# A change to a kernel

A Trainium2 kernel in Tile. Each change is traced through the code before it is run; then its result is given, and at the end why.

## The inputs

From the reference program:

~~~python
kernel_name = 'mk_gnn_ffn_d1_gnn_r8_6ff0ff'
~~~

The reference program's inputs, by name, type and shape:

~~~text
x: float32 [6250, 512]
src: int32 [100000]
dst: int32 [100000]
edge_attr_8: float32 [100000, 8]
L0_gnn_W: float32 [512, 512]
L0_gnn_b: float32 [512]
L0_gnn_w_att_src: float32 [8, 64]
L0_gnn_w_att_dst: float32 [8, 64]
L0_ffn_Wa: float32 [3, 160, 160]
L0_ffn_ba: float32 [3, 160]
L0_ffn_Ws: float32 [3, 160, 160]
L0_ffn_bs: float32 [3, 160]
~~~

## The kernel

This version passes the check below. Parts that the changes do not touch are left out, as marked.

~~~python
import math
import numpy as np
import concourse.bass as bass
import concourse.tile as tile
from concourse import mybir
from concourse.bass import ds
F32 = mybir.dt.float32
BF16 = mybir.dt.bfloat16
I32 = mybir.dt.int32
AF = mybir.ActivationFunctionType
ALU = mybir.AluOpType
AX = mybir.AxisListType
SP_ONLY = [mybir.EngineType.SP]
IN_RANGE = "edge endpoints are node numbers"
P = 128
D = 512
HEADS = 8
HD = 64
HW_ = HD + 1
ROW = HEADS * HW_
CPW = 3
WE = CPW * P
SPAN = 64
EPS = 1e-5
FAR = 99999
NEG = -1.0e30
MAGIC = 12582912.0
RANGE = 80.0
PB = 4
ACT_HEADS = 1
GBUFS = 4
# ... lines 32 to 35 left out
class Plan:
    def __init__(self, n, e):
        self.N, self.E = n, e
        self.NT = NT = -(-n // P)
        self.NP = NT * P
        self.NCH = -(-e // P)
        self.NW = -(-self.NCH // CPW)
        self.W0 = -(-self.NW // 2)
        self.NG = self.W0
# ... lines 45 to 48 left out
        self.TB = TB = min(int(node(self.W0)) // P, NT - 1)
        self.base = [0, TB * P]
        def group_of(t, s):
            w = math.sqrt(min((t + 1) * P, n) / n) * e / WE + 1.0
            return min(max(int(math.ceil(w)) - self.first[s], 0), self.NG - 1)
        self.ready = {}
        for t in range(NT):
            self.ready[t] = self.NG - 1 if t == TB else group_of(t, 0 if t < TB else 1)
        self.early = group_of(TB, 1)
        order = sorted(range(NT), key=lambda t: (self.ready[t], t == TB, t))
        sizes, k = [], NT
        for c in TAIL if NT > 2 * PB else []:
# ... lines 61 to 66 left out
        for c in sizes:
            self.batches.append(order[i : i + c])
# ... lines 69 to 71 left out
    def heads_after(self, g):
        return min(g + 1, self.NG - 1)
    def ring_windows(self, g):
        out = []
        for k in range(P):
            h = g - ((g - k // 2) % (P // 2))
            s = k % 2
            out.append(self.first[s] + h if 0 <= h < self.count[s] else -1)
        return out
def host_arrays(plan, x, src, dst, attr, W, b, wsrc, wdst, Wa, ba, Ws, bs):
    c = np.ascontiguousarray
    f = np.float32
    N, E, NT, NP, NCH, NW = plan.N, plan.E, plan.NT, plan.NP, plan.NCH, plan.NW
    A = {}
    xp = np.zeros((NP, D), f)
    xp[:N] = x
    A["x"] = xp
    xq = xp.reshape(P, NT, 4, P)
    A["xT"] = c(xq.transpose(1, 3, 2, 0)).reshape(NT, P, 4 * P)
    ep = NCH * P
    sp = np.zeros(ep, np.int32)
    sp[:E] = src
    dp = np.full(ep, FAR, np.int32)
    dp[:E] = dst
    dn = np.full(ep, FAR, np.int32)
    dn[: E - 1] = dst[1:]
    ap = np.zeros((ep, HEADS), f)
    ap[:E] = attr
    cho = []
    for g in range(plan.NG):
        for k in range(2):
            for q in range(CPW):
                ch = (plan.first[k] + g) * CPW + q
                cho.append(ch if g < plan.count[k] and ch < NCH else -1)
    cho = np.array(cho)
    good = cho >= 0
    NC = len(cho)
    def chunks(a, fill):
        o = np.full((NC,) + a.shape[1:], fill, a.dtype)
        o[good] = a[cho[good]]
        return o
    A["src_l"] = c(chunks(sp.reshape(NCH, P), 0).T)
    A["dst_l"] = c(chunks(dp.reshape(NCH, P), FAR).T)
    A["dnx_l"] = c(chunks(dn.reshape(NCH, P), FAR).T)
    A["attr_l"] = c(chunks(ap.reshape(NCH, P, HEADS), 0).transpose(1, 0, 2)).reshape(P, NC * HEADS)
    A["src_e"] = c(sp.reshape(NCH, P, 1))
    A["dst_e"] = c(dp.reshape(NCH, P, 1))
    A["attr_e"] = c(ap.reshape(NCH, P, HEADS))
    lo = np.zeros(NW + 1, np.int32)
    lo[:NW] = dp[0 : NW * WE : WE][:NW]
    lo[0] = 0
    lo[NW] = N - 1
    dw = np.full((NW, WE), FAR, np.int32)
    dw.reshape(-1)[:ep] = dp
    NWB = plan.NWB = -(-2 * plan.NG // P)
    dr = np.full((NWB * P, WE), FAR, np.int32)
    lc = np.zeros((NWB * P,), np.int32)
    LW = plan.LW = 4 * -(-(2 * plan.NG) // 4)
    lr = np.full((1, LW), N - 1, np.int32)
    ln = np.full((1, LW), N - 1, np.int32)
    for w in range(NW):
        g, k = plan.group(w)
        dr[2 * g + k] = dw[w]
        lc[2 * g + k] = lo[w]
        lr[0, 2 * g + k] = lo[w]
        ln[0, 2 * g + k] = lo[w + 1]
# ... lines 138 to 143 stand in the diff
        h = plan.heads_after(g)
        for k, w in enumerate(plan.ring_windows(h)):
            if w >= 0:
                lq[k, col] = lo[w]
        w = plan.first[s] + min(g + 1, plan.count[s])
        above.append((lo[w] if w < NW else FAR, (t + 1) * P))
        w = plan.first[s] + h - P // 2
        if w >= plan.first[s]:
            below.append((lo[w], t * P))
    for t in range(NT):
        if t == plan.TB:
            h = plan.heads_after(plan.ready[t])
            w = h - P // 2
            for k, w_ in enumerate(plan.ring_windows(h)):
                if w_ >= 0 and w_ < plan.W0:
                    lq[k, t] = lo[w_]
            if w >= 0:
                below.append((lo[w], t * P))
        else:
            tile_case(t, t, plan.ready[t], 0 if t < plan.TB else 1)
    tile_case(NT, plan.TB, plan.early, 1)
    above.append((lo[plan.W0], plan.TB * P))
    below.append((lo[plan.W0], (plan.TB + 1) * P))
    A["lo_q"] = lq
    nr = max(len(above), len(below))
    ready = np.zeros((1, 2, nr), np.int32)
    need = np.zeros((1, 2, nr), f)
    ready[0, 0], need[0, 0] = FAR, 0
    ready[0, 1], need[0, 1] = 0, FAR
    for k, l in enumerate((above, below)):
        for q, (a, b_) in enumerate(l):
            ready[0, k, q], need[0, k, q] = a, b_
    A["ready"] = ready.reshape(1, 2 * nr)
    A["need"] = need.reshape(1, 2 * nr)
    A["W"] = c(W)
    A["vec"] = c(np.stack([b, wsrc.reshape(-1), wdst.reshape(-1)]).reshape(1, 3 * D))
    feat_rows = [(0, 2), (1, 3)]
    l0 = np.zeros((P, 5 * P), f)
    l1 = np.zeros((P, 2 * P + 2 * 32 + 5 * P), f)
    l2 = np.zeros((P, 4 * 32 + P), f)
    b0 = np.zeros((P, 5), f)
    b1 = np.zeros((P, 5), f)
    b2 = np.zeros((P, 1), f)
    pick = np.zeros((P, 8), f)
    o = 0
    lcol = 2 * P + 64
    for k, (Wt, bt) in enumerate(((Wa, ba), (Ws, bs))):
        l1[:, k * P : (k + 1) * P] = Wt[1][:P, :P].T
        l1[:, 2 * P + 32 * k : 2 * P + 32 * (k + 1)] = Wt[1][P:, :P].T
        for p in range(2):
            q = 2 * k + p
            for col, row in ((0, feat_rows[p][0]), (1, feat_rows[p][1]), (35, 4), (36, 5)):
                l0[row, q * P : (q + 1) * P] = Wt[0][:P, col]
                l0[row, 4 * P + 32 * q : 4 * P + 32 * (q + 1)] = Wt[0][P:, col]
# ... lines 198 to 201 left out
            l1[32 * q : 32 * q + 32, lcol + q * P : lcol + (q + 1) * P] = Wt[1][:P, P:].T
            l1[32 * q : 32 * q + 32, lcol + 4 * P + 32 * q : lcol + 4 * P + 32 * (q + 1)] = Wt[1][P:, P:].T
            for r in ((100,), (100, 101))[p]:
                l2[:, 32 * q + r - 100] = Wt[2][r, :P]
                l2[32 * q : 32 * q + 32, 4 * 32 + 32 * q + r - 100] = Wt[2][r, P:]
                b2[32 * q + r - 100, 0] = bt[2][r]
                pick[32 * q + r - 100, 3 * k + (0 if p == 0 else r - 99)] = 1
    A["l0"], A["l1"], A["l2"], A["fb0"], A["fb1"], A["fb2"] = l0, l1, l2, b0, b1, b2
    K = np.zeros((P, 128 + 64 + 1 + 64 + 16 + 128 + 8), f)
    K[:, 0:128] = np.arange(128)
    K[:, 128:192] = (np.arange(64) + 1) % 64
    K[:, 192] = np.arange(128) % 64
    K[:, 193:257] = np.tile(16 - np.arange(16), 4)
    K[:, 257:273] = np.arange(16) + 1
    K[:, 273:401] = np.eye(128)
    K[:, 401:409] = pick
    A["const"] = K
    return A
def bc(ap, shape):
    return ap.to_broadcast(shape)
def rsqrt_steps(nc, pool, v, n, out):
    i = pool.tile([P, n], I32, name="rs_i")
    t = pool.tile([P, n], F32, name="rs_t")
    yield "V", 0.07
    nc.vector.tensor_scalar(i, v.bitcast(I32), 1, None, op0=ALU.logical_shift_right)
    yield "V", 0.07
    nc.vector.tensor_scalar(i, i, -1.0, float(0x5F3759DF), op0=ALU.mult, op1=ALU.add)
    y = i.bitcast(F32)
    for k in range(3):
        yield "V", 0.07
        nc.vector.tensor_tensor(out=t, in0=y, in1=y, op=ALU.mult)
        yield "V", 0.07
        nc.vector.scalar_tensor_tensor(t, t, -0.5, v, op0=ALU.mult, op1=ALU.mult)
        yield "V", 0.07
        nc.vector.scalar_tensor_tensor(out, t, 1.5, y, op0=ALU.add, op1=ALU.mult)
        y = out
def run_all(steps):
    for _ in steps:
        pass
class Filler:
    def __init__(self):
        self.waiting = {1: [], 2: []}
        self.active = {1: None, 2: None}
    def add(self, stage, make):
        self.waiting[stage].append(make)
    def idle(self):
        return not any(self.waiting.values()) and not any(self.active.values())
    def _advance(self, stage, t):
        a = self.active[stage]
        try:
            a[1] = next(a[0])
            a[2] = t
        except StopIteration as e:
            if DEBUG: print("stage", stage, "done at it", t / 6.25, "waiting", {k: len(v) for k, v in self.waiting.items()})
            self.active[stage] = None
            if e.value is not None:
                self.waiting[stage + 1].append(e.value)
    def pump(self):
        for engine in "VPAS":
            self.slot(engine, 0.0, 1e9, True)
    def slot(self, engine, t, budget, anyhow=False):
        used = 0.0
        for stage in (2, 1):
            while used < budget:
                if self.active[stage] is None:
                    behind = len(self.waiting[2]) + (self.active[2] is not None)
                    if not self.waiting[stage] or (stage == 1 and behind > 1):
                        break
                    self.active[stage] = [self.waiting[stage].pop(0)(), None, 0.0]
                    self._advance(stage, t)
                    if self.active[stage] is None:
                        continue
                steps, (eng, dur, *free), done = self.active[stage]
                if eng != engine or (done > t + used and not free and not anyhow):
                    break
# ... lines 277 to 283 stand in the diff
    PSUM = bass.MemoryType.PSUM
    dram = tc.alloc_tile_pool(name="dram", bufs=1, space=bass.MemoryType.DRAM)
    cp = tc.alloc_tile_pool(name="cp", bufs=1)
    T = dram.tile([NP, ROW], F32, name="T")
    EDM = dram.tile([2 * NP + SPAN, 48], BF16, name="EDM")
    AGG = [dram.tile([NP + P, ROW], F32, name="AGG0"), dram.tile([NP + P, ROW], F32, name="AGG1")]
    ks = cp.tile([P, 409], F32, name="ks")
    nc.sync.dma_start(ks, const)
    iota = ks[:, 0:128]
    cmap = ks[:, 128:192]
    pmod = ks[:, 192:193]
    c16 = ks[:, 193:257]
    i16 = ks[:, 257:273]
    ident = ks[:, 273:401]
# ... lines 298 to 315 stand in the diff
    q0 = cp.tile([P, 5], F32, name="q0")
# ... lines 317 to 436 stand in the diff
        nc.vector.tensor_reduce(out=mm[:, 8:16], in_=esv, axis=AX.X, op=ALU.min)
        nc.vector.tensor_scalar(mm[:, 8:16], mm[:, 8:16], -1.0, None, op0=ALU.mult)
        pm = nq.tile([P, D], F32, name="pq")
        nc.tensor.transpose(pm[:16, :P], mm, ident)
        mc = n1.tile([16, 1], F32, name="mc")
        nc.vector.tensor_reduce(out=mc, in_=pm[:16, :P], axis=AX.X, op=ALU.max)
        mcb = n1.tile([16, P], F32, name="mcb")
        nc.vector.tensor_scalar(mcb, ones[:16, :], mc, None, op0=ALU.mult)
# ... lines 445 to 466 stand in the diff
        stats = p1.tile([P, nt, 2], F32, name="st2")
        X2 = p1.tile([P, nt, 112], F32, name="X2")
        yield "V", 0.1
        nc.vector.tensor_scalar(rs, agv[:, :, :, HD], 1e-37, None, op0=ALU.max)
        yield "V", 0.27
        nc.vector.reciprocal(rs, rs)
        def scale(i):
            nc.vector.tensor_tensor(out=agv[:, i, :, 0:HD], in0=agv[:, i, :, 0:HD], in1=bc(rs[:, i, :, None], [P, HEADS, HD]), op=ALU.mult)
        def add(i):
            xv_ = xs[:, i, :].rearrange("p (h d) -> p h d", h=HEADS)
            nc.vector.tensor_tensor(out=xv_, in0=xv_, in1=agv[:, i, :, 0:HD], op=ALU.add)
        st = [None] * nt
        def stat(i):
            st[i] = p1.tile([P, 6], F32, name=f"bn{i}")
            nc.vector.bn_stats(st[i], xs[:, i, :])
        def aggr(i):
            nc.vector.bn_aggr(stats[:, i, :], st[i])
        stages = (scale, add, stat, aggr)
        for k in range(nt + 3):
            for q in (3, 2, 1, 0):
                if 0 <= k - q < nt:
                    yield "V", (0.07 if q == 3 else 0.6), FREE
                    stages[q](k - q)
        var = p1.tile([P, nt], F32, name="var2")
        rstd = p1.tile([P, nt], F32, name="rstd2")
        nmr = p1.tile([P, nt], F32, name="nmr")
        sc = p1.tile([P, nt], F32, name="sc")
        yield "V", 0.07
        nc.vector.tensor_scalar(var, stats[:, :, 1], EPS, None, op0=ALU.add)
        yield from rsqrt_steps(nc, p1, var, nt, rstd)
        yield "V", 0.07
        nc.vector.scalar_tensor_tensor(nmr, stats[:, :, 0], -1.0, rstd, op0=ALU.mult, op1=ALU.mult)
        yield "V", 0.07, FREE
        nc.vector.tensor_scalar(sc, rstd, 1.0, None, op0=ALU.add)
        for i in range(nt):
            yield ("A", 0.37, FREE) if i else ("A", 0.37)
            nc.scalar.activation(X2[:, i, 0:107], xs[:, i, 0:107], AF.Identity, bias=nmr[:, i : i + 1], scale=rstd[:, i : i + 1])
        for i in range(nt):
            yield "A", 0.71, FREE
            nc.scalar.activation(xs[:, i, :], xs[:, i, :], AF.Identity, bias=nmr[:, i : i + 1], scale=sc[:, i : i + 1])
        V = p1.tile([P, nt, 4, 16], F32, name="V")
        mx = p1.tile([P, nt, 4], F32, name="mx")
        ft = p1.tile([P, nt, 8], F32, name="ft")
        gk = p1.tile([P, nt, 3], F32, name="gk")
# ... lines 511 to 513 left out
        nc.vector.scalar_tensor_tensor(V.rearrange("p t a b -> p t (a b)"), X2[:, :, 16:80], 0.5, bc(c16[:, None, :], [P, nt, 64]),
                                       op0=ALU.is_gt, op1=ALU.mult)
        yield "V", 0.07, FREE
        nc.vector.tensor_scalar(gk, X2[:, :, 0:3], 0.5, None, op0=ALU.is_gt)
        yield "V", 0.34, FREE
        nc.vector.tensor_reduce(out=mx, in_=V, axis=AX.X, op=ALU.max)
        yield "V", 0.08, FREE
        nc.vector.tensor_tensor(out=mk, in0=gk[:, :, 1:3], in1=bc(gk[:, :, 0:1], [P, nt, 2]), op=ALU.mult)
        yield "V", 0.08, FREE
        nc.vector.tensor_scalar(ft[:, :, 0:4], mx, 0.0, 16.0, op0=ALU.is_gt, op1=ALU.mult)
        yield "V", 0.08, FREE
        nc.vector.tensor_tensor(out=ac, in0=mk[:, :, 1:2], in1=gk[:, :, 1:2], op=ALU.mult)
        yield "V", 0.08, FREE
        nc.vector.tensor_tensor(out=ft[:, :, 0:4], in0=ft[:, :, 0:4], in1=mx, op=ALU.subtract)
        yield "V", 0.08, FREE
        nc.vector.tensor_tensor(out=mk[:, :, 1:2], in0=mk[:, :, 1:2], in1=ac, op=ALU.subtract)
# ... lines 530 to 532 left out
        nc.vector.tensor_tensor(out=ac, in0=mk[:, :, 0:1], in1=mk[:, :, 1:2], op=ALU.add)
        yield "P", 0.21 * nt
        pf = pp.tile([P, D], F32, name="pf")
        for i in range(nt):
            nc.tensor.transpose(pf[:6, i * P : (i + 1) * P], ft[:, i, 0:6], ident)
        yield "A", 0.55
        nc.scalar.activation(F[:6, : nt * P], pf[:6, : nt * P], AF.Copy)
        return mk, ac
    def ffn(nt, p1, hp, pp, F, mk, ac, O, store):
# ... lines 542 to 546 left out
        def first(q):
            ps[q] = pp.tile([P, D], F32, name="pg")
            nc.tensor.matmul(ps[q][:, :n], w0[:, q * P : (q + 1) * P], F[:, :n], start=True, stop=True)
        def second(q):
            p_ = ps[q] = pp.tile([P, D], F32, name="pg")
            lcol = 2 * P + 64
            if q < 4:
                k = q // 2
                nc.tensor.matmul(p_[:, :n], w1[:, k * P : (k + 1) * P], H0[:, q, :], start=True, stop=False)
                nc.tensor.matmul(p_[:, :n], w1[:, lcol + q * P : lcol + (q + 1) * P], H0[:, 4, :], start=False, stop=True)
            else:
                nc.tensor.matmul(p_[:, :n], w1[:, lcol + 4 * P : lcol + 5 * P], H0[:, 4, :], start=True, stop=False, skip_group_check=True)
                for c in range(4):
                    k = c // 2
                    nc.tensor.matmul(p_[32 * c : 32 * c + 32, :n], w1[:, 2 * P + 32 * k : 2 * P + 32 * (k + 1)], H0[:, c, :],
                                     start=False, stop=True, tile_position=(0, 32 * c), skip_group_check=True)
        for mm, H, qb, cost in ((first, H0, q0, us), (second, H1, q1, 2 * us)):
            for pair in ((0, 1), (2, 3), (4,)):
# ... lines 565 to 567 left out
                for q in pair:
                    yield ("A", nt / 4 * 0.57, FREE) if q % 2 else ("A", nt / 4 * 0.57)
                    nc.scalar.activation(H[:, q, :], ps[q][:, :n], AF.Relu, bias=qb[:, q : q + 1])
        yield "P", 2 * us
        py = pp.tile([P, D], F32, name="pg")
        nc.tensor.matmul(py[:, :n], w2[:, P : 2 * P], H1[:, 4, :], start=True, stop=False, skip_group_check=True)
        for c in range(4):
            nc.tensor.matmul(py[32 * c : 32 * c + 32, :n], w2[:, 32 * c : 32 * c + 32], H1[:, c, :], start=False, stop=True,
                             tile_position=(0, 32 * c), skip_group_check=True)
        yt = p1.tile([P, n], F32, name="yt")
        yield "A", nt / 4 * 0.57
        nc.scalar.activation(yt, py[:, :n], AF.Identity, bias=q2)
        pz = pp.tile([P, D], F32, name="pg")
# ... lines 581 to 588 left out
        nc.vector.tensor_tensor(out=y, in0=pzv[:, :, 0:3], in1=bc(mk[:, :, 0:1], [P, nt, 3]), op=ALU.mult)
        yield "V", 0.08, FREE
        nc.vector.tensor_tensor(out=y2, in0=pzv[:, :, 3:6], in1=bc(mk[:, :, 1:2], [P, nt, 3]), op=ALU.mult)
        yield "V", 0.08
        nc.vector.tensor_tensor(out=y, in0=y, in1=y2, op=ALU.add)
# ... lines 594 to 596 left out
        nc.vector.scalar_tensor_tensor(y, y, 0.5, bc(ac, [P, nt, 3]), op0=ALU.is_gt, op1=ALU.mult)
        yield "V", 0.08, FREE
        nc.vector.tensor_scalar(y2, y2, MAGIC, None, op0=ALU.add)
        yield "V", 0.08, FREE
        nc.vector.tensor_tensor(out=O[:, :, 160:161], in0=O[:, :, 160:161], in1=y[:, :, 2:3], op=ALU.add)
        yield "V", 0.08, FREE
        nc.vector.tensor_scalar(y2, y2, MAGIC - 1.0, None, op0=ALU.subtract)
        yield "V", 0.08
        nc.vector.tensor_tensor(out=y2, in0=y2, in1=bc(ac, [P, nt, 3]), op=ALU.mult)
        yield "V", 0.2
        nc.vector.tensor_tensor(out=oh, in0=bc(y2[:, :, 0:2, None], [P, nt, 2, 16]), in1=bc(i16[:, None, None, :], [P, nt, 2, 16]), op=ALU.is_equal)
        yield "V", 0.2
        nc.vector.scalar_tensor_tensor(O[:, :, 128:160], oh.rearrange("p t a b -> p t (a b)"), 2.0, O[:, :, 128:160], op0=ALU.mult, op1=ALU.add)
        yield "S", 0.5
        store()
    with tc.tile_pool(name="gp", bufs=GBUFS) as gp, tc.tile_pool(name="sp2", bufs=2) as sp2, tc.tile_pool(name="ep", bufs=1) as ep, \
            tc.tile_pool(name="fp", bufs=1) as fp, tc.tile_pool(name="f2", bufs=2) as f2, tc.tile_pool(name="hp", bufs=1) as hp, \
            tc.tile_pool(name="pA", bufs=1, space=PSUM) as pA, tc.tile_pool(name="pL", bufs=1, space=PSUM) as pL, \
            tc.tile_pool(name="pH", bufs=2, space=PSUM) as pH, tc.tile_pool(name="pF", bufs=1, space=PSUM) as pF, \
            tc.tile_pool(name="pG", bufs=2, space=PSUM) as pG, tc.manual_schedule():
# ... lines 617 to 619 left out
        for r in range(2):
            t_ = ep.tile([P, PB * P], F32, name=f"F{r}")
            nc.vector.memset(t_, 0.0)
            FF.append(t_)
        NR = 5
        EB = []
        for r in range(NR):
            eb = ep.tile([P, 2, 48], BF16, name=f"eb{r}")
            nc.vector.memset(eb, 0.0)
            EB.append(eb)
        LX = pL.tile([P, D], F32, name="LX")
        L = LX[:, 0:WE]
        X = LX[:, WE : WE + CPW * 32].rearrange("p (c w k) -> p c w k", w=2, k=16)
        H2 = ROW // 2
        HV = HEADS - ACT_HEADS
        lo_vals = {}
        class Group:
            def __init__(self, g):
                self.g, self.c0 = g, g * 2 * CPW
                self.per = []
                for k in range(2):
                    w = plan.first[k] + g
                    self.per.append(min(CPW, NCH - w * CPW) if g < plan.count[k] else 0)
                self.nw = 2 if self.per[1] else 1
                self.whole = self.per == [CPW, CPW]
            def gather(self):
                self.G = gp.tile([P, 2 * CPW, ROW], F32, name="G")
                self.Gv = self.G.rearrange("p (w c) (h d) -> p w c h d", w=2, h=HEADS)
                for w in range(2):
                    for j in range(self.per[w]):
                        c = self.c0 + w * CPW + j
                        nc.gpsimd.indirect_dma_start(out=self.G[:, w * CPW + j, :], out_offset=None, in_=T[:, :],
                                                     in_offset=bass.IndirectOffsetOnAxis(ap=src_sb[:, c : c + 1], axis=0))
            def edm(self):
                g = self.g
                if g % 2 == 0:
                    _, rv = nc.values_load_multi_w_load_instructions(
                        lreg[0:1, 2 * g : 2 * g + 4], engines=SP_ONLY, min_val=0, max_val=NP - 1,
# ... lines 658 to 660 left out
                for w in range(self.nw):
                    nc.sync.dma_start(EB[g % NR][64 * w : 64 * w + 64, w, :], EDM[ds(lo_vals[2 * g + w] + plan.base[w], SPAN), :])
            def spread(self):
                blk, k = divmod(2 * self.g, P)
                for w in range(2):
                    nc.tensor.matmul(L[64 * w : 64 * w + 64, :], bc(idb[:, k + w : k + w + 1], [P, 64]), drow[:, blk, :],
# ... lines 667 to 670 left out
            def expand(self):
                eb = EB[self.g % NR]
                for c in range(CPW):
                    for part in range(3):
                        nc.tensor.matmul(X[:, c], self.ST[:, c * P : (c + 1) * P], eb[:, :, 16 * part : 16 * part + 16],
                                         start=(part == 0), stop=(part == 2))
            def parts(self):
                if self.whole:
                    return [(slice(0, 2), slice(0, CPW))]
                return [(slice(w, w + 1), slice(0, n)) for w, n in enumerate(self.per) if n]
            def scores(self, k):
                if k == 0:
                    self.Z = sp2.tile([P, 2, CPW, HEADS], F32, name="Z")
                Xv = X.rearrange("p c w k -> p w c k")
                for w, c in self.parts():
                    Z = self.Z[:, w, c, :]
                    if k == 0:
                        nc.vector.tensor_tensor(out=Z, in0=self.Gv[:, w, c, :, HD], in1=Xv[:, w, c, 0:8], op=ALU.add)
                    elif k == 1:
                        nc.vector.scalar_tensor_tensor(Z, Z, 0.2, Z, op0=ALU.mult, op1=ALU.max)
                    elif k == 2:
                        nc.vector.tensor_tensor(out=Z, in0=Z, in1=Xv[:, w, c, 8:16], op=ALU.subtract)
                    else:
                        nc.vector.tensor_scalar(Z, Z, 0.0, None, op0=ALU.min)
            def exps(self):
                for w, c in self.parts():
                    nc.scalar.activation(self.Gv[:, w, c, :, HD], self.Z[:, w, c, :], AF.Exp)
            def weights(self):
                c0 = self.c0
                self.Wt = sp2.tile([P, 2, CPW, HEADS], F32, name="Wt")
                at = attr_sb[:, c0 * HEADS : (c0 + 2 * CPW) * HEADS].rearrange("p (w c h) -> p w c h", w=2, h=HEADS)
                for w, c in self.parts():
                    nc.vector.tensor_tensor(out=self.Wt[:, w, c, :], in0=self.Gv[:, w, c, :, HD], in1=at[:, w, c, :], op=ALU.mult)
            def select_edges(self):
                c0 = self.c0
                self.S = sp2.tile([P, 2 * CPW, SPAN], F32, name="S")
                nc.vector.tensor_tensor(out=self.S, in0=bc(dloc[:, c0 : c0 + 6, None], [P, 6, SPAN]), in1=bc(cmap[:, None, :], [P, 6, SPAN]),
                                        op=ALU.is_equal)
            def messages(self, engine, w):
# ... lines 710 to 713 left out
                if engine == "V":
                    nc.vector.tensor_tensor(out=G[:, :n, 0:HV, 0:HD], in0=G[:, :n, 0:HV, 0:HD],
                                            in1=bc(Wt[:, :n, 0:HV, None], [P, n, HV, HD]), op=ALU.mult)
                else:
                    for j in range(n):
                        for h in range(HV, HEADS):
                            nc.scalar.activation(G[:, j, h, 0:HD], G[:, j, h, 0:HD], AF.Copy, scale=Wt[:, j, h : h + 1])
            def sums(self):
                self.A = pA.tile([P, 2, 512], F32, name="A")
                for c in range(CPW):
                    for h in range(2):
                        for w in range(self.nw):
                            if c < self.per[w]:
                                nc.tensor.matmul(self.A[64 * w : 64 * w + 64, h, :H2], self.S[:, 3 * w + c, :],
                                                 self.G[:, 3 * w + c, H2 * h : H2 * h + H2], start=(c == 0), stop=(c == self.per[w] - 1),
                                                 tile_position=(0, 64 * w), skip_group_check=True)
            def evacuate(self):
                self.R = sp2.tile([P, 2, H2], F32, name="R")
                k = 64 * self.nw
                nc.scalar.activation(self.R[:k], self.A[:k, :, :H2], AF.Copy)
            def write(self):
                g, Rf = self.g, self.R.rearrange("p a b -> p (a b)")
                for w in range(self.nw):
                    k = SPAN if (w, g) != (0, NG - 1) else SPAN - 1
                    nc.sync.dma_start(AGG[w][ds(lo_vals[2 * g + w] + 1, k), :], Rf[64 * w : 64 * w + k, :])
# ... lines 739 to 743 left out
        class Batch:
            def __init__(self, bi):
# ... lines 746 to 748 left out
                self.xs = f2.tile([P, self.nt, D], F32, name="xs", bufs=3)
                self.done = [False, False]
            def load(self, i):
                t = self.ts[i]
                k = 0 if t <= TB else 1
                r = t * P - plan.base[k]
                nc.sync.dma_start(self.ag[:, i, :], AGG[k][r : r + P, :])
                nc.sync.dma_start(self.xs[:, i, :], x[t * P : (t + 1) * P, :])
            def steps(self):
                F = FF[self.bi % 2]
                mk, ac = yield from residual(self.nt, fp, f2, pF, self.ag, self.xs, F)
                self.done[0] = True
                return lambda: self.more(F, mk, ac)
            def more(self, F, mk, ac):
# ... lines 763 to 765 left out
                yield from ffn(self.nt, fp, hp, pG, F, mk, ac, self.xs, store)
                self.done[1] = True
        class Heads:
            def __init__(self, dest, col, t, bi):
                self.dest, self.col, self.t, self.bi = dest, col, t, bi
            def pick(self):
                self.Q = f2.tile([P, P], F32, name="Q", bufs=4)
                nc.vector.tensor_scalar(self.Q, iota, float(self.t * P), loq[:, self.col : self.col + 1], op0=ALU.add, op1=ALU.is_equal)
            def mm(self):
                self.pq = [pH.tile([P, D], F32, name="ph") for _ in range(2)]
                for h in range(2):
                    nc.tensor.matmul(self.pq[h][:, :H2], self.Q, ring[:, h * H2 : (h + 1) * H2], start=True, stop=True)
            def add(self):
                for h in range(2):
                    a = self.dest[:, h * H2 : (h + 1) * H2]
                    nc.vector.tensor_tensor(out=a, in0=a, in1=self.pq[h][:, :H2], op=ALU.add)
        both = ep.tile([P, ROW], F32, name="both")
        groups = [Group(g) for g in range(NG)]
        def at(g, stage, *a):
            if 0 <= g < NG:
# ... lines 786 to 804 left out
        IT = 6.25
        g = -1
        while g < NG + 3 or not fill.idle():
            g += 1
            t0 = g * IT
            over = g > NG
# ... lines 811 to 877 left out
    with tc.If(flag > 0):
        with tc.tile_pool(name="s1", bufs=1) as s1, tc.tile_pool(name="sP", bufs=1, space=PSUM) as sP, \
                tc.tile_pool(name="sF", bufs=2, space=PSUM) as sF:
            base = s1.tile([P, 1], F32, name="base")
            nc.vector.memset(base, 0.0)
            def edge_scores(j):
# ... lines 884 to 905 left out
                pt = sP.tile([P, D], F32, name="spt")
# ... lines 907 to 964 left out
    plan = Plan(arrs[0].shape[0], arrs[1].shape[0])
# ... lines 966 to 977 left out
~~~

## The check

Each version is built for the chip and then run in the instruction-level simulator with its race detector on. The run must end, and the outputs must be finite and agree with the reference within bounds. A version can fail by a data race, a semaphore race, a deadlock, NaN or inf, wrong values, a read of memory that it has not written, or a refusal by the build. The simulator fills memory that was never written with NaN and refuses most reads of bytes that still belong to an earlier tile. Tile gives a tile its slot at its first write; tiles of one tag take their slots in the order in which the code first writes them, while other ready work may be reordered; a deadlock over slots is found when the kernel is built.

## Change 1, to the kernel above

~~~diff
--- before.py
+++ after.py
@@ -138,6 +138,10 @@
     A["dst_w"] = c(dr.reshape(NWB, P, WE).transpose(1, 0, 2)).reshape(P, NWB * WE)
     A["lo_c"] = c(lc.reshape(NWB, P).T)
     A["lo_r"], A["lon_r"] = lr, ln
+    cv = np.zeros((1, LW), np.int32)
+    for k, rows in ((0, (plan.TB + 1) * P), (1, (NT - plan.TB) * P)):
+        cv[0, k : 2 * plan.NG : 2] = np.minimum(SPAN * np.arange(plan.NG), rows - SPAN)
+    A["cov"] = cv
     lq = np.full((P, NT + 1), -1, np.int32)
     above, below = [], []
     def tile_case(col, t, g, s):
@@ -277,7 +281,7 @@
                 used += dur
                 self._advance(stage, max(done if free else 0.0, t + used + 0.12))
 def program(tc, plan, x, xT, src_l, dst_l, dnx_l, attr_l, src_e, dst_e, attr_e, dst_w, lo_r, lon_r,
-            lo_c, lo_q, ready, need, W, vec, l0, l1, l2, fb0, fb1, fb2, const, out):
+            cov, lo_c, lo_q, ready, need, W, vec, l0, l1, l2, fb0, fb1, fb2, const, out):
     nc = tc.nc
     N, NT, NP, NCH, NG, NWB = plan.N, plan.NT, plan.NP, plan.NCH, plan.NG, plan.NWB
     NC, LW, TB = 2 * CPW * NG, plan.LW, plan.TB
@@ -298,18 +302,17 @@
     pick = ks[:, 401:409]
     src_sb = cp.tile([P, NC], I32, name="src_sb")
     attr_sb = cp.tile([P, NC * HEADS], F32, name="attr_sb")
-    loi = cp.tile([1, LW], I32, name="loi")
     lreg = cp.tile([1, LW], I32, name="lreg")
     dloc = cp.tile([P, NC], F32, name="dloc")
     drow = cp.tile([P, NWB, WE], BF16, name="drow")
     loq = cp.tile([P, NT + 1], F32, name="loq")
     idb = cp.tile([P, P], BF16, name="idb")
-    nc.vector.tensor_copy(idb, ident)
     bad = cp.tile([1, 8], F32, name="bad")
-    nc.vector.memset(bad, 0.0)
     ones = cp.tile([P, P], F32, name="ones")
-    nc.vector.memset(ones, 1.0)
     mxb = cp.tile([P, 16], F32, name="mxb")
+    ES = cp.tile([P, NT, HEADS], F32, name="ES")
+    EV = cp.tile([P, NT, 16], F32, name="EV")
+    E3 = cp.tile([P, NT, 3, 16], BF16, name="E3")
     w0 = cp.tile([P, 5 * P], F32, name="w0")
     w1 = cp.tile([P, 2 * P + 64 + 5 * P], F32, name="w1")
     w2 = cp.tile([P, 2 * P], F32, name="w2")
@@ -317,120 +320,184 @@
     q1 = cp.tile([P, 5], F32, name="q1")
     q2 = cp.tile([P, 1], F32, name="q2")
     with tc.tile_pool(name="n1", bufs=1) as n1, tc.tile_pool(name="n2", bufs=2) as n2, \
-            tc.tile_pool(name="n3", bufs=3) as n3, tc.tile_pool(name="np", bufs=3, space=PSUM) as npp, \
-            tc.tile_pool(name="nq", bufs=2, space=PSUM) as nq:
-        vb = n1.tile([P, 3 * D], F32, name="vb")
-        nc.scalar.dma_start(vb, vec.to_broadcast([P, 3 * D]))
-        WT = n1.tile([P, 4, D], F32, name="WT")
-        for oc in range(4):
-            wt = n2.tile([P, D], F32, name="wt")
-            nc.sync.dma_start(wt, W[oc * P : (oc + 1) * P, :])
-            ms = n2.tile([P, 1], F32, name="ms")
-            nc.vector.tensor_reduce(out=ms, in_=wt, axis=AX.X, op=ALU.add)
-            nc.vector.tensor_scalar(ms, ms, 1.0 / D, None, op0=ALU.mult)
-            nc.vector.tensor_scalar(wt, wt, ms, None, op0=ALU.subtract)
-            pt = npp.tile([P, D], F32, name="pt")
-            for kc in range(4):
-                nc.tensor.transpose(pt[:, kc * P : (kc + 1) * P], wt[:, kc * P : (kc + 1) * P], ident)
-            nc.scalar.activation(WT[:, :, oc * P : (oc + 1) * P], pt.rearrange("p (k o) -> p k o", k=4), AF.Copy)
-        ES = n1.tile([P, NT, HEADS], F32, name="ES")
-        EV = n1.tile([P, NT, 16], F32, name="EV")
+            tc.tile_pool(name="n3", bufs=3) as n3, tc.tile_pool(name="n4", bufs=4) as n4, \
+            tc.tile_pool(name="np", bufs=4, space=PSUM) as npp, \
+            tc.tile_pool(name="nq", bufs=1, space=PSUM) as nq, tc.manual_schedule():
         xv = x.rearrange("(p t) d -> p t d", t=NT)
         Tv = T.rearrange("(p t) d -> p t d", t=NT)
-        NB = 7
-        for t0 in range(0, NT, NB):
-            nb = min(NB, NT - t0)
-            stats = n2.tile([P, NB, 2], F32, name="stats")
-            for i in range(nb):
-                xr = n3.tile([P, D], F32, name="xr")
-                nc.scalar.dma_start(xr, xv[:, t0 + i, :])
-                st = n2.tile([P, 6], F32, name="bn_st")
-                nc.vector.bn_stats(st, xr)
-                nc.vector.bn_aggr(stats[:, i, :], st)
-            var = n2.tile([P, NB], F32, name="var")
-            nc.vector.tensor_scalar(var[:, :nb], stats[:, :nb, 1], EPS, None, op0=ALU.add)
-            rstd = n2.tile([P, NB], F32, name="rstd")
-            run_all(rsqrt_steps(nc, n2, var[:, :nb], nb, rstd[:, :nb]))
-            for i in range(nb):
-                t = t0 + i
-                xt = n3.tile([P, D], F32, name="xt")
-                nc.sync.dma_start(xt, xT[t])
-                ph = npp.tile([P, D], F32, name="pt")
-                for kc in range(4):
-                    nc.tensor.matmul(ph, xt[:, kc * P : (kc + 1) * P], WT[:, kc, :], start=(kc == 0), stop=(kc == 3))
-                u = n2.tile([P, D], F32, name="u")
-                nc.vector.scalar_tensor_tensor(u, ph, rstd[:, i : i + 1], vb[:, 0:D], op0=ALU.mult, op1=ALU.add)
-                tr = n3.tile([P, HEADS, HW_], F32, name="tr")
-                uv = u.rearrange("p (h d) -> p h d", h=HEADS)
-                hv = tr[:, :, 0:HD]
-                nc.vector.scalar_tensor_tensor(hv, uv, 0.2, uv, op0=ALU.mult, op1=ALU.max)
-                for k in range(2):
-                    m = n2.tile([P, HEADS, HD], F32, name=f"m{k}")
-                    wv = vb[:, (k + 1) * D : (k + 2) * D].rearrange("p (h d) -> p h d", h=HEADS)
-                    nc.gpsimd.tensor_tensor(out=m, in0=hv, in1=wv, op=ALU.mult)
-                    o = ES[:, t, :] if k == 0 else EV[:, t, 0:HEADS]
-                    nc.vector.tensor_reduce(out=o, in_=m, axis=AX.X, op=ALU.add)
-                nc.scalar.activation(tr[:, :, HD : HW_], ES[:, t, :, None], AF.Copy)
-                nc.sync.dma_start(Tv[:, t, :], tr.rearrange("p h d -> p (h d)"))
+        RB = 7
+        LEAD = RB + 1
+        xr, xt, pt, tr, m01 = {}, {}, {}, {}, {}
+        nm = n1.tile([P, NT], F32, name="nm")
+        ssq = n1.tile([P, NT], F32, name="ssq")
+        rstd = n1.tile([P, NT], F32, name="rstd")
+        waste = n1.tile([P, D], F32, name="waste")
+        def load_x(t):
+            if t < NT:
+                xr[t] = n4.tile([P, D], F32, name="xr")
+                nc.scalar.dma_start(xr[t], xv[:, t, :])
+        def load_xT(t):
+            if t < NT:
+                xt[t] = n4.tile([P, D], F32, name="xt")
+                nc.sync.dma_start(xt[t], xT[t])
+        def stats(t):
+            if t < NT:
+                nc.scalar.activation(waste, xr[t], AF.Copy, scale=-1.0 / D, accum_out=nm[:, t : t + 1])
+                nc.scalar.activation(waste, xr[t], AF.Square, bias=nm[:, t : t + 1], accum_out=ssq[:, t : t + 1])
+        def rstd_steps(t0):
+            n = min(RB, NT - t0)
+            var = n2.tile([P, RB], F32, name="var")
+            yield "V", 0.07
+            nc.vector.tensor_scalar(var[:, :n], ssq[:, t0 : t0 + n], 1.0 / D, EPS, op0=ALU.mult, op1=ALU.add)
+            yield from rsqrt_steps(nc, n2, var[:, :n], n, rstd[:, t0 : t0 + n])
+        wts, pw = [], []
+        for oc in range(4):
+            wt = n4.tile([P, D], F32, name="wt")
+            nc.sync.dma_start(wt, W[oc * P : (oc + 1) * P, :])
+            wts.append(wt)
+        for t in range(4):
+            load_x(t)
+        for t in range(4):
+            load_xT(t)
+        vb = n1.tile([P, 3 * D], F32, name="vb")
+        nc.sync.dma_start(vb, vec.to_broadcast([P, 3 * D]))
+        nc.vector.memset(bad, 0.0)
+        nc.vector.memset(ones, 1.0)
         zr = n1.tile([P, ROW], F32, name="zr")
-        nc.vector.memset(zr, 0.0)
-        for k, tiles in ((0, TB + 1), (1, NT - TB)):
-            for t in range(tiles):
-                nc.scalar.dma_start(AGG[k][t * P : (t + 1) * P, :], zr)
-        nc.scalar.dma_start(loi, lo_r)
-        nc.scalar.dma_start(src_sb, src_l)
+        nc.gpsimd.memset(zr, 0.0)
+        z = n1.tile([P, 48], BF16, name="z")
+        nc.gpsimd.memset(z, 0.0)
+        nc.vector.tensor_copy(idb, ident)
+        WT = n1.tile([P, 4, D], F32, name="WT")
+        ms = n1.tile([P, 4], F32, name="ms")
+        for oc in range(4):
+            wt = wts[oc]
+            nc.scalar.activation(waste, wt, AF.Copy, scale=-1.0 / D, accum_out=ms[:, oc : oc + 1])
+            nc.vector.tensor_scalar(wt, wt, ms[:, oc : oc + 1], None, op0=ALU.add)
+            p_ = npp.tile([P, D], F32, name="pt")
+            for kc in range(4):
+                nc.tensor.transpose(p_[:, kc * P : (kc + 1) * P], wt[:, kc * P : (kc + 1) * P], ident)
+            nc.vector.tensor_copy(WT[:, :, oc * P : (oc + 1) * P], p_.rearrange("p (k o) -> p k o", k=4))
+        for t in range(LEAD):
+            stats(t)
+            load_x(t + 4)
+        run_all(rstd_steps(0))
+        loi = n1.tile([1, LW], I32, name="loi")
+        lon = n1.tile([1, LW], I32, name="lon")
+        cvi = n1.tile([1, LW], I32, name="cvi")
         ti = n1.tile([P, NC], I32, name="ti")
         tj = n1.tile([P, NC], I32, name="tj")
-        nc.scalar.dma_start(ti, dst_l)
-        nc.scalar.dma_start(tj, dnx_l)
         lob = n1.tile([P, LW], I32, name="lob")
-        nc.scalar.dma_start(lob, lo_r.to_broadcast([P, LW]))
         dw = n1.tile([P, NWB, WE], I32, name="dw")
-        nc.scalar.dma_start(dw, dst_w.rearrange("p (b e) -> p b e", b=NWB))
         lci = n1.tile([P, NWB], I32, name="lci")
-        nc.scalar.dma_start(lci, lo_c)
         lqi = n1.tile([P, NT + 1], I32, name="lqi")
-        nc.scalar.dma_start(lqi, lo_q)
-        nc.sync.dma_start(attr_sb, attr_l)
-        nc.scalar.dma_start(w0, l0)
-        nc.scalar.dma_start(w1, l1)
-        nc.scalar.dma_start(w2, l2)
-        nc.scalar.dma_start(q0, fb0)
-        nc.scalar.dma_start(q1, fb1)
-        nc.scalar.dma_start(q2, fb2)
-        nc.vector.tensor_tensor(
-            out=dloc.rearrange("p (w c) -> p w c", c=CPW), in0=ti.rearrange("p (w c) -> p w c", c=CPW),
-            in1=bc(lob[:, : 2 * NG, None], [P, 2 * NG, CPW]), op=ALU.subtract)
-        lcf = n1.tile([P, NWB], F32, name="lcf")
-        nc.vector.tensor_copy(lcf, lci)
-        for blk in range(NWB):
-            nc.vector.tensor_scalar(drow[:, blk, :], dw[:, blk, :], lcf[:, blk : blk + 1], None, op0=ALU.subtract)
-        nc.vector.tensor_copy(loq, lqi)
-        lv, lrv = (a.rearrange("p (g k) -> p g k", k=2) for a in (loi, lreg))
-        nc.vector.tensor_scalar(lrv[:, :, 0:1], lv[:, :, 0:1], (TB + 1) * P - 1, None, op0=ALU.min)
-        nc.vector.tensor_scalar(lrv[:, :, 1:2], lv[:, :, 1:2], plan.base[1], 0, op0=ALU.subtract, op1=ALU.max)
-        v = n1.tile([P, NC], F32, name="v")
-        nc.vector.tensor_tensor(out=v, in0=tj, in1=ti, op=ALU.is_lt)
-        vs = n1.tile([P, 1], F32, name="vs")
-        nc.vector.tensor_reduce(out=vs, in_=v, axis=AX.X, op=ALU.add)
-        pv = nq.tile([P, D], F32, name="pq")
-        nc.tensor.matmul(pv[0:1, 0:1], vs, ones[:, 0:1], start=True, stop=True)
-        nc.vector.tensor_copy(bad[:, 0:1], pv[0:1, 0:1])
-        lon = n1.tile([1, LW], I32, name="lon")
-        nc.scalar.dma_start(lon, lon_r)
-        sp = n1.tile([1, LW], F32, name="sp")
-        nc.vector.tensor_tensor(out=sp, in0=lon, in1=loi, op=ALU.subtract)
-        nc.vector.tensor_scalar(sp, sp, SPAN - 0.5, None, op0=ALU.is_gt)
-        nc.vector.tensor_reduce(out=bad[:, 1:2], in_=sp, axis=AX.X, op=ALU.add)
         nr = ready.shape[1] // 2
         rd = n1.tile([1, 2, nr], I32, name="rd")
         nd = n1.tile([1, 2, nr], F32, name="nd")
-        nc.scalar.dma_start(rd, ready.rearrange("a (k n) -> a k n", k=2))
-        nc.scalar.dma_start(nd, need.rearrange("a (k n) -> a k n", k=2))
+        lcf = n1.tile([P, NWB], F32, name="lcf")
+        v = n1.tile([P, NC], F32, name="v")
+        vs = n1.tile([P, 1], F32, name="vs")
+        sp = n1.tile([1, LW], F32, name="sp")
         df = n1.tile([1, 2, nr], F32, name="df")
-        nc.vector.tensor_tensor(out=df[:, 0, :], in0=rd[:, 0, :], in1=nd[:, 0, :], op=ALU.is_lt)
-        nc.vector.tensor_tensor(out=df[:, 1, :], in0=rd[:, 1, :], in1=nd[:, 1, :], op=ALU.is_ge)
-        nc.vector.tensor_reduce(out=bad[:, 2:3], in_=df.rearrange("p k n -> p (k n)"), axis=AX.X, op=ALU.add)
+        bx = n1.tile([1, 2], F32, name="bx")
+        cf = n1.tile([1, LW], F32, name="cf")
+        aux = [
+            (loi, lo_r), (lon, lon_r), (cvi, cov), (rd, ready.rearrange("a (k n) -> a k n", k=2)),
+            (nd, need.rearrange("a (k n) -> a k n", k=2)), (ti, dst_l), (tj, dnx_l), (lob, lo_r.to_broadcast([P, LW])),
+            (dw, dst_w.rearrange("p (b e) -> p b e", b=NWB)), (lci, lo_c), (lqi, lo_q), (src_sb, src_l), (attr_sb, attr_l),
+            (w0, l0), (w1, l1), (w2, l2), (q0, fb0), (q1, fb1), (q2, fb2), (EDM[NP : NP + SPAN, :], z[:SPAN, :]),
+        ]
+        for k, rows in ((0, (0, TB * P)), (1, (0, (NT - 1 - TB) * P))):
+            for r in sorted(set(rows)):
+                aux.append((AGG[k][r : r + P, :], zr))
+        def index_steps():
+            yield
+            nc.vector.tensor_tensor(out=sp, in0=lon, in1=loi, op=ALU.subtract)
+            nc.vector.tensor_scalar(sp, sp, SPAN - 0.5, None, op0=ALU.is_gt)
+            yield
+            nc.vector.tensor_reduce(out=bad[:, 1:2], in_=sp, axis=AX.X, op=ALU.add)
+            nc.vector.tensor_tensor(out=df[:, 0, :], in0=rd[:, 0, :], in1=nd[:, 0, :], op=ALU.is_lt)
+            nc.vector.tensor_tensor(out=df[:, 1, :], in0=rd[:, 1, :], in1=nd[:, 1, :], op=ALU.is_ge)
+            yield
+            nc.vector.tensor_reduce(out=bad[:, 2:3], in_=df.rearrange("p k n -> p (k n)"), axis=AX.X, op=ALU.add)
+            yield
+            nc.vector.tensor_tensor(out=v, in0=tj, in1=ti, op=ALU.is_lt)
+            yield
+            nc.vector.tensor_reduce(out=vs, in_=v, axis=AX.X, op=ALU.add)
+            pv = nq.tile([P, D], F32, name="pq")
+            nc.tensor.matmul(pv[0:1, 0:1], vs, ones[:, 0:1], start=True, stop=True)
+            yield
+            nc.vector.tensor_copy(bad[:, 0:1], pv[0:1, 0:1])
+            nc.vector.tensor_tensor(
+                out=dloc.rearrange("p (w c) -> p w c", c=CPW), in0=ti.rearrange("p (w c) -> p w c", c=CPW),
+                in1=bc(lob[:, : 2 * NG, None], [P, 2 * NG, CPW]), op=ALU.subtract)
+            yield
+            nc.vector.tensor_reduce(out=bx[:, 0:1], in_=bad[:, 0:3], axis=AX.X, op=ALU.add)
+            nc.vector.tensor_copy(lcf, lci)
+            nc.vector.tensor_scalar(bx[:, 1:2], bx[:, 0:1], 1.0, None, op0=ALU.min)
+            for blk in range(NWB):
+                yield
+                nc.vector.tensor_scalar(drow[:, blk, :], dw[:, blk, :], lcf[:, blk : blk + 1], None, op0=ALU.subtract)
+            nc.vector.tensor_copy(loq, lqi)
+            yield
+            lv, lrv = (a.rearrange("p (g k) -> p g k", k=2) for a in (loi, sp))
+            nc.vector.tensor_scalar(lrv[:, :, 0:1], lv[:, :, 0:1], (TB + 1) * P - 1, None, op0=ALU.min)
+            nc.vector.tensor_scalar(lrv[:, :, 1:2], lv[:, :, 1:2], plan.base[1], 0, op0=ALU.subtract, op1=ALU.max)
+            yield
+            nc.vector.tensor_tensor(out=cf, in0=cvi, in1=sp, op=ALU.subtract)
+            yield
+            nc.vector.scalar_tensor_tensor(lreg, cf, bx[:, 1:2], sp, op0=ALU.mult, op1=ALU.add)
+        work = index_steps()
+        chain = iter(())
+        for t in range(NT + 3):
+            load_x(t + LEAD + 4)
+            if t + 4 < NT:
+                load_xT(t + 4)
+            if t >= 2:
+                for _ in range(2):
+                    if aux:
+                        o, i_ = aux.pop(0)
+                        nc.sync.dma_start(o, i_)
+            if t < NT:
+                pt[t] = npp.tile([P, D], F32, name="pt")
+                for kc in range(4):
+                    nc.tensor.matmul(pt[t], xt[t][:, kc * P : (kc + 1) * P], WT[:, kc, :], start=(kc == 0), stop=(kc == 3))
+            stats(t + LEAD)
+            if (t + 1) % RB == 0 and t + 1 < NT:
+                chain = rstd_steps(t + 1)
+            next(chain, None)
+            next(chain, None)
+            k = t - 1
+            if 0 <= k < NT:
+                u = n2.tile([P, D], F32, name="u")
+                nc.vector.scalar_tensor_tensor(u, pt[k], rstd[:, k : k + 1], vb[:, 0:D], op0=ALU.mult, op1=ALU.add)
+                next(chain, None)
+                tr[k] = n4.tile([P, HEADS, HW_], F32, name="tr")
+                uv = u.rearrange("p (h d) -> p h d", h=HEADS)
+            j = t - 2
+            red = [(tr[j][:, :, HD], m01[j][0]), (EV[:, j, 0:HEADS], m01[j][1])] if 0 <= j < NT else []
+            if red:
+                nc.vector.tensor_reduce(out=red[0][0], in_=red[0][1], axis=AX.X, op=ALU.add)
+                next(chain, None)
+            if 0 <= k < NT:
+                nc.vector.scalar_tensor_tensor(tr[k][:, :, 0:HD], uv, 0.2, uv, op0=ALU.mult, op1=ALU.max)
+                next(chain, None)
+                m01[k] = []
+                for q in range(2):
+                    m = n2.tile([P, HEADS, HD], F32, name=f"m{q}")
+                    wv = vb[:, (q + 1) * D : (q + 2) * D].rearrange("p (h d) -> p h d", h=HEADS)
+                    nc.gpsimd.tensor_tensor(out=m, in0=tr[k][:, :, 0:HD], in1=wv, op=ALU.mult)
+                    m01[k].append(m)
+            if red:
+                nc.sync.dma_start(Tv[:, j, :], tr[j].rearrange("p h d -> p (h d)"))
+                nc.vector.tensor_reduce(out=red[1][0], in_=red[1][1], axis=AX.X, op=ALU.add)
+                next(chain, None)
+                nc.scalar.activation(ES[:, j, :, None], tr[j][:, :, HD : HW_], AF.Copy)
+            if t >= 8 and (t % 2 == 0 or t > 30):
+                next(work, None)
+            next(chain, None)
+        run_all(work)
+        assert not aux
         mm = n1.tile([P, 16], F32, name="mm")
         esv = ES.rearrange("p t h -> p h t")
         nc.vector.tensor_reduce(out=mm[:, 0:8], in_=esv, axis=AX.X, op=ALU.max)
@@ -445,22 +512,18 @@
         pb = nq.tile([P, D], F32, name="pq")
         nc.tensor.matmul(pb[:, 0:16], mcb, ident[:16, :16], start=True, stop=True)
         nc.vector.tensor_copy(mxb, pb[:, 0:16])
-        sr = n1.tile([1, 8], F32, name="sr")
-        nc.vector.tensor_tensor(out=sr, in0=mxb[0:1, 0:8], in1=mxb[0:1, 8:16], op=ALU.add)
-        nc.vector.tensor_scalar(sr, sr, RANGE, None, op0=ALU.is_le)
-        nc.vector.tensor_scalar(sr, sr, -1.0, 1.0, op0=ALU.mult, op1=ALU.add)
-        nc.vector.tensor_reduce(out=bad[:, 3:4], in_=sr, axis=AX.X, op=ALU.add)
-        nc.vector.tensor_tensor(out=EV[:, :, 8:16], in0=EV[:, :, 0:8], in1=bc(mxb[:, None, 0:8], [P, NT, 8]), op=ALU.add)
-        nc.vector.scalar_tensor_tensor(EV[:, :, 8:16], EV[:, :, 8:16], 0.2, EV[:, :, 8:16], op0=ALU.mult, op1=ALU.max)
-        E3 = n1.tile([P, NT, 3, 16], BF16, name="E3")
-        for k in range(3):
-            nc.vector.tensor_copy(E3[:, :, k, :], EV)
-            if k < 2:
-                nc.vector.tensor_tensor(out=EV, in0=EV, in1=E3[:, :, k, :], op=ALU.subtract)
-        nc.sync.dma_start(EDM[0:NP, :].rearrange("(p t) c -> p t c", t=NT), E3.rearrange("p t k c -> p t (k c)"))
-        z = n1.tile([P, 48], BF16, name="z")
-        nc.vector.memset(z, 0.0)
-        nc.sync.dma_start(EDM[NP : NP + SPAN, :], z[:SPAN, :])
+    nc.vector.tensor_tensor(out=EV[:, :, 8:16], in0=EV[:, :, 0:8], in1=bc(mxb[:, None, 0:8], [P, NT, 8]), op=ALU.add)
+    nc.vector.scalar_tensor_tensor(EV[:, :, 8:16], EV[:, :, 8:16], 0.2, EV[:, :, 8:16], op0=ALU.mult, op1=ALU.max)
+    for k in range(3):
+        nc.vector.tensor_copy(E3[:, :, k, :], EV)
+        if k < 2:
+            nc.vector.tensor_tensor(out=EV, in0=EV, in1=E3[:, :, k, :], op=ALU.subtract)
+    nc.sync.dma_start(EDM[0:NP, :].rearrange("(p t) c -> p t c", t=NT), E3.rearrange("p t k c -> p t (k c)"))
+    sr = cp.tile([1, 8], F32, name="sr")
+    nc.vector.tensor_tensor(out=sr, in0=mxb[0:1, 0:8], in1=mxb[0:1, 8:16], op=ALU.add)
+    nc.vector.tensor_scalar(sr, sr, RANGE, None, op0=ALU.is_le)
+    nc.vector.tensor_scalar(sr, sr, -1.0, 1.0, op0=ALU.mult, op1=ALU.add)
+    nc.vector.tensor_reduce(out=bad[:, 3:4], in_=sr, axis=AX.X, op=ALU.add)
     def residual(nt, p1, p2, pp, ag, xs, F):
         agv = ag.rearrange("p t (h d) -> p t h d", h=HEADS)
         rs = p1.tile([P, nt, HEADS], F32, name="rs")
~~~

### Trace

1. Hunks in order.
- Host: a new array `cov` of shape (1, LW).
- `program` takes `cov`.
- Constants: `loi` leaves `cp`; `ES`, `EV`, `E3` enter it; the `idb`, `bad`, `ones` writes move.
- Node phase: rewritten under `tc.manual_schedule()`. New pool `n4` has 4 slots per tag (`xr`, `xt`, `wt`, `tr`). `np` grows from 3 to 4 banks and `nq` drops to 1. Statistics move to ScalarE. AGG zeroing shrinks to edge tiles. The index work becomes a generator, and `lreg` is built from `sp`, `cf`, `bx`.
- Tail: the EV, E3, EDM and `bad[:, 3:4]` work moves out of the pools.

2. `cov`. Does a window leave AGG? The largest entry is `rows - SPAN`. The write starts at that value +1 and takes 64 rows, so it ends at rows + 1, inside NP + P. The EDM read from such a start stays inside 2·NP + SPAN.

3. Moved constants. `ones` and `bad` are set by VectorE before their first uses in `index_steps`. `idb` is copied after `ks` arrives. `loi` now lives in `n1`, and every printed read of it is inside that pool. The added `cp` bytes per partition are NT·(32 + 64 + 96); the total cannot be formed, because some tiles of the pools are unseen.

4. Statistics. `nm` sums x·(−1/D), which is −mean. `Square` with bias `nm` gives the sum of (x−mean)². `ssq`/D + EPS is therefore the variance input. Weights add −mean, matching the removed subtraction. `waste` is rewritten only by ScalarE and never read. Both bias and `accum_out` are [P, 1] SBUF columns, which ScalarE accepts.

5. The rstd chain. `rstd_steps(0)` covers columns 0 to 6, after stats 0 to 7. At t=6 `stats(14)` is traced before `rstd_steps(7)`, so inputs 7 to 13 exist. The generator has 12 yields and needs 13 `next` calls to finish. Iterations t=6 and t=7 give seven each, 14 in all. Column 7 is first read at t=8, so the value exists. The final group uses n = NT − t0 and reads no unwritten column.

6. The `tr` and `m` pipeline. At t the code handles k=t−1 and j=t−2. `m0` and `m1` have two slots: tile j+1 is written while j is reduced, and j+2 reuses a slot after j's reduction. `tr[j]` column HD is reduced before the T store, and `0:HD` was written one trip earlier. With `range(NT + 3)`, j reaches NT−1, so all of `ES` and `EV[:, :, 0:HEADS]` is filled.

7. Matmul banks. Four `pt` banks plus one `pq` is five of eight. The output of `pt[t]` is 512 fp32, one bank; it is consumed one trip later, and `start` is given at kc=0.

8. Index order. `aux` holds 20 items plus at most four zeroing stores, two per trip from t=2, finished by t=13. The first work `next`, at t=8, does nothing. At t=10 `lon` and `loi` are read, issued at t=2. `ti`, `tj` go at t=4 and t=5, `lob` at t=5, `dw` at t=6, all before their traced reads.

9. AGG rows no longer zeroed. Could a middle row stay NaN? A window writes `lo + 1` to `lo + 64`. On the ordinary path the next start is less than 64 rows away, so rows join; ends fall in the zeroed first and last tiles. If `bad` is set, `bx[:, 1:2]` becomes 1 and `lreg` becomes `cov`. The branch `If(flag > 0)` is mostly left out.

10. `xr` slots. Do four suffice? Before the loop, loads 0 to 3 are issued. `for t in range(LEAD): stats(t); load_x(t + 4)` with LEAD 8 then reads 0 to 7 and loads 4 to 11. Tiles 8, 9, 10 and 11 now fill all four slots, unread.

11. Loop trip t=0 begins with `load_x(t + LEAD + 4)`, which is `load_x(12)`. Its first write needs the slot of `xr[8]`. That slot is free only after both activations of `stats(8)`, written later in the same trip as `stats(t + LEAD)`. The load is `nc.scalar.dma_start`, and `stats` is `nc.scalar.activation`. Both are on the Activation queue. The Trainium skill states that a semaphore wait for a DMA happens on the issuing sequencer before dispatch, and that ScalarE's queue is strict FIFO. In written order the load waits on an instruction behind it.

12. Compare `load_xT(t + 4)`. At t=0 it asks for a fifth `xt` slot before the matmul reads `xt[0]`. The wait sits on the SP queue while the reader is TensorE, so per-engine written order still lets it advance: `xt[0]` is already loaded and the `WT` copies depend only on earlier work. The same look-ahead is harmless there and circular for `xr`.

13. Can `stats(8)` pass in front of `load_x(12)`? The phase is wrapped in `tc.manual_schedule()`, whose name points to written order. Under free reordering `stats(8)` is ready and could be hoisted, which would break the cycle. No printed line settles how far the wrapper fixes the order. The prologue puts `stats(t)` ahead of `load_x(t + 4)`, the order that needs no hoist. A middle trip, t=20, repeats the cycle: `load_x(32)` wants the slot of 28 before `stats(28)`. The last trips do not load.

14. Tail. The EV work reads `mxb` and `EV` from `cp`, and the E3 store follows its three copies. `sr` is now in `cp`. EDM's zero rows are stored from `z` by an `aux` entry, and no later access uses `z` after its pool closes.

15. Weighing. The arithmetic, coverage and index order all close. The one exposed place is the `xr` ring: four slots, a fifth load on the Activation queue, and the freeing reads behind it on that queue. Given a manual schedule, the likely outcome is a slot cycle found at build; a pass would need the scheduler to move `stats(8)` ahead.

Verdict before the run: it deadlocks (chance of passing: 42 in 100).

### Result

The version deadlocked.

~~~text
DeadlockException: Deadlock detected!
Tile xr_241 (needed by I-242, InstDMACopy from kernel.py::338) is waiting for a slot of tag 'xr' (without tag= or offset=, a tile's tag is its name) of pool 'n4' (bufs=4); all of that tag's slots are held by xr_194, xr_198, xr_202, xr_206.
Tile tr_361 (needed by I-363, InstTensorScalarPtr from kernel.py::483) is waiting for a slot of tag 'tr' (without tag= or offset=, a tile's tag is its name) of pool 'n4' (bufs=4); all of that tag's slots are held by tr_265, tr_286, tr_311, tr_336.
Tile pt_467 (needed by I-468, InstMatmult from kernel.py::464) is waiting for a slot of tag 'pt' (without tag= or offset=, a tile's tag is its name) of pool 'np' (bufs=4); all of that tag's slots are held by pt_352, pt_377, pt_411, pt_442.
If the tiles on a line above must be live at the same time, raise bufs= for their tag or give some of them another tag.
  line 1037, in kernel: with tile.TileContext(nc) as tc:
~~~

## Trying a fix

Step 11 found this fault: `xr_241` is tile 12, wanted by `I-242`, and `xr_194` to `xr_206` are tiles 8 to 11. The `tr_361` and `pt_467` lines follow from the stalled Activation queue. The repair tried here traces `stats(t + LEAD)` before that load.

~~~diff
--- before.py
+++ after.py
@@ -451,5 +451,4 @@
         chain = iter(())
         for t in range(NT + 3):
-            load_x(t + LEAD + 4)
             if t + 4 < NT:
                 load_xT(t + 4)
@@ -464,4 +463,5 @@
                     nc.tensor.matmul(pt[t], xt[t][:, kc * P : (kc + 1) * P], WT[:, kc, :], start=(kc == 0), stop=(kc == 3))
             stats(t + LEAD)
+            load_x(t + LEAD + 4)
             if (t + 1) % RB == 0 and t + 1 < NT:
                 chain = rstd_steps(t + 1)
~~~

Tile t + 12 now takes the slot of tile t + 8 after both of its reading activations, as in the prologue, so four slots suffice. No tile or byte is added. The `xt`, `tr`, `pt`, `m0` and `m1` rings free their slots through earlier work. What remains is a fault hidden behind the build stop: values, unzeroed AGG rows, or the left-out fallback code. A pass is likely. Chance of passing: 82 in 100.

The patched version passed the check.

The run confirms that the move suffices, though the patched version was not run on a chip. The patch cures the fault and keeps the look-ahead; it gives up no possible overlap, since the load needed that freed slot anyway. In the forecast, "free their slots through earlier work" is false of `xt`: trip 0 writes `load_xT(t + 4)`, tile 4, before the matmuls that read `xt[0]`. Step 12 explains why that wait is harmless.

## Why change 1 failed

An engine's instructions keep their written order inside `tc.manual_schedule()`, so a wait for a slot must not stand before its own engine's freeing read. That rule is inferred from the wrapper's name, the message and the repair; no printed line states it. Before the change, each `xr` was loaded just before its `bn_stats`, three slots served, the reader was VectorE and no wrapper stood round the phase.

The other two waits follow. The `ES[:, j, :, None]` copies on ScalarE stand behind the load, so tr[0] to tr[3] stay held. VectorE stops in trip 5 at tr[4], and pt[5] to pt[8] stay unread when pt[9] asks for a bank.

On a chip. The build stops while the instructions are being ordered, so no program exists and nothing reaches a chip.

The trace in hindsight. The trace's verdict was right, by the right cause. Steps 10 and 11 decided it and hold.

Step 13 left open how far the wrapper fixes the order: "No printed line settles how far the wrapper fixes the order". The result settles that `stats(8)` was not hoisted. Step 12's view of `xt` is borne out, since the patched version passed with `load_xT(t + 4)` in its old place. The trace did not foresee the stalls on `tr` and `pt`. Step 3's count of added `cp` bytes leaves out `sr`, which also enters `cp`, and `loi`, which leaves it. Step 9's "If `bad` is set" is too wide: `bx` sums only `bad[:, 0:3]`, so the range flag in `bad[:, 3:4]` does not turn `lreg` into `cov`. Step 9 left the flagged branch open because most of its lines are left out; the patched version passed the check, but that does not show that its inputs took that branch.

To carry over. When loads are moved ahead by a fixed lead under a manual schedule, count the ring's unread tiles at loop entry and check that the read freeing the next slot stands before the load if both are issued from the same engine. If they are on different engines, follow the reader's own waits back and check that none of them leads to the load.
